# Prologue rework: routing by halves, alternating partition halves for the shift stage, and the residual update moved behind the group pipeline

A Trainium2 kernel in raw Bass, reviewed for correctness before it was run.

## The reference

~~~python
import numpy as np
import jax
import jax.numpy as jnp
def _softmax(x, axis=-1):
    return jax.nn.softmax(x, axis=axis)
def _gelu(x):
    return jax.nn.gelu(x, approximate=True)
def _silu(x):
    return jax.nn.silu(x)
def _sigmoid(x):
    return jax.nn.sigmoid(x)
def _layernorm(x, axis=-1, eps=1e-05):
    m = jnp.mean(x, axis=axis, keepdims=True)
    v = jnp.var(x, axis=axis, keepdims=True)
    return (x - m) / jnp.sqrt(v + eps)
def _scatter_add(tgt, idx, src, axis=0):
    return tgt.at[idx].add(src)
def _segment_sum(src, seg, n):
    return jax.ops.segment_sum(src, seg, n)
kernel_name = 'mk_prb_d1_jaxref_r8_9a9192'
def setup_inputs(seed: int=0):
    np.random.seed(seed)
    _w = jnp.asarray
    def _L0_attn_setup():
        import jax, jax.numpy as jnp
        import numpy as np
        import math
        HID_DIM = 128
        NUM_HEADS = 8
        QK_DIM = HID_DIM // 8
        key = jax.random.key(seed)
        ks = jax.random.split(key, 7)
        B, M, C = (4, 256, HID_DIM)
        gain = math.sqrt(2.0)
        def xavier(k, fan_in, fan_out):
            std = gain * math.sqrt(2.0 / (fan_in + fan_out))
            a = math.sqrt(3.0) * std
            return jax.random.uniform(k, (fan_out, fan_in), jnp.float32, -a, a)
        x = jax.random.normal(ks[0], (B, M, C), jnp.float32)
        Wq = xavier(ks[1], C, QK_DIM)
        Wk = xavier(ks[2], C, QK_DIM)
        Wv = xavier(ks[3], C, C)
        bq = jnp.zeros((QK_DIM,), jnp.float32)
        bk = jnp.zeros((QK_DIM,), jnp.float32)
        bv = jnp.zeros((C,), jnp.float32)
        gamma = jnp.zeros((1,), jnp.float32)
        return {'x': x, 'Wq': Wq, 'bq': bq, 'Wk': Wk, 'bk': bk, 'Wv': Wv, 'bv': bv, 'gamma': gamma}
    _L0_attn_in = _L0_attn_setup()
    def _L0_ffn_setup():
        import math
        import jax, jax.numpy as jnp
        import numpy as np
        B, S, H = (4, 512, 128)
        FFN = 512
        E = 16
        N_ZERO, N_COPY, N_CONST = (1, 1, 2)
        MLP_START = N_ZERO + N_COPY + N_CONST
        E_MLP = E - MLP_START
        TOP_K = 2
        CAP_FACTOR = 1.0
        EPS = 1e-05
        def _rmsnorm(x, w, eps):
            return x * jax.lax.rsqrt(jnp.mean(x * x, axis=-1, keepdims=True) + eps) * w
        key = jax.random.key(seed)
        ks = jax.random.split(key, 6)
        std = jnp.float32(0.02)
        return {'x': jax.random.normal(ks[0], (B, S, H), jnp.float32), 'norm_weight': jnp.ones((H,), jnp.float32), 'router_weight': jax.random.normal(ks[1], (E, H), jnp.float32) * std, 'router_bias': jnp.zeros((E,), jnp.float32), 'fc1_weight': jax.random.normal(ks[2], (E_MLP, FFN, H), jnp.float32) * std, 'fc1_bias': jnp.zeros((E_MLP, FFN), jnp.float32), 'fc2_weight': jax.random.normal(ks[3], (E_MLP, H, FFN), jnp.float32) * std, 'fc2_bias': jnp.zeros((E_MLP, H), jnp.float32), 'constant_vectors': jax.random.normal(ks[4], (N_CONST, H), jnp.float32) * std}
    _L0_ffn_in = _L0_ffn_setup()
    _d = {'L0_attn_x': _L0_attn_in['x'], 'L0_attn_Wq': _L0_attn_in['Wq'], 'L0_attn_bq': _L0_attn_in['bq'], 'L0_attn_Wk': _L0_attn_in['Wk'], 'L0_attn_bk': _L0_attn_in['bk'], 'L0_attn_Wv': _L0_attn_in['Wv'], 'L0_attn_bv': _L0_attn_in['bv'], 'L0_attn_gamma': _L0_attn_in['gamma'], 'L0_ffn_norm_weight': _L0_ffn_in['norm_weight'], 'L0_ffn_router_weight': _L0_ffn_in['router_weight'], 'L0_ffn_router_bias': _L0_ffn_in['router_bias'], 'L0_ffn_fc1_weight': _L0_ffn_in['fc1_weight'], 'L0_ffn_fc1_bias': _L0_ffn_in['fc1_bias'], 'L0_ffn_fc2_weight': _L0_ffn_in['fc2_weight'], 'L0_ffn_fc2_bias': _L0_ffn_in['fc2_bias'], 'L0_ffn_constant_vectors': _L0_ffn_in['constant_vectors']}
    _x0 = _d['L0_attn_x']
    _d['L0_attn_x'] = jax.random.normal(jax.random.fold_in(jax.random.key(seed), 1), (8, 1024, 128), dtype=_x0.dtype)
    del _x0
    return _d
def reference(L0_attn_x, L0_attn_Wq, L0_attn_bq, L0_attn_Wk, L0_attn_bk, L0_attn_Wv, L0_attn_bv, L0_attn_gamma, L0_ffn_norm_weight, L0_ffn_router_weight, L0_ffn_router_bias, L0_ffn_fc1_weight, L0_ffn_fc1_bias, L0_ffn_fc2_weight, L0_ffn_fc2_bias, L0_ffn_constant_vectors):
    def _L0_attn_ref(x, Wq, bq, Wk, bk, Wv, bv, gamma):
        import jax, jax.numpy as jnp
        import numpy as np
        import math
        HID_DIM = 128
        NUM_HEADS = 8
        QK_DIM = HID_DIM // 8
        B, M, C = x.shape
        H = NUM_HEADS
        dqk = QK_DIM // H
        dv = C // H
        q = (x @ Wq.T + bq).reshape(B, M, H, dqk)
        k = (x @ Wk.T + bk).reshape(B, M, H, dqk)
        v = (x @ Wv.T + bv).reshape(B, M, H, dv)
        scores = jnp.einsum('bmhd,bnhd->bhmn', q, k) / math.sqrt(dqk)
        scores = jnp.where(scores >= 0, scores, 0.2 * scores)
        beta = jax.nn.softmax(scores, axis=-1)
        out = jnp.einsum('bhmn,bnhd->bmhd', beta, v).reshape(B, M, C)
        return gamma * out + x
    def _L0_ffn_ref(x, norm_weight, router_weight, router_bias, fc1_weight, fc1_bias, fc2_weight, fc2_bias, constant_vectors):
        import math
        import jax, jax.numpy as jnp
        import numpy as np
        B, S, H = (4, 512, 128)
        FFN = 512
        E = 16
        N_ZERO, N_COPY, N_CONST = (1, 1, 2)
        MLP_START = N_ZERO + N_COPY + N_CONST
        E_MLP = E - MLP_START
        TOP_K = 2
        CAP_FACTOR = 1.0
        EPS = 1e-05
        def _rmsnorm(x, w, eps):
            return x * jax.lax.rsqrt(jnp.mean(x * x, axis=-1, keepdims=True) + eps) * w
        Bsz, Sl, Hd = x.shape
        N = Bsz * Sl
        CAP = int(math.ceil(CAP_FACTOR * N * TOP_K / E))
        x_flat = x.reshape(N, Hd)
        xn = _rmsnorm(x_flat, norm_weight, EPS)
        logits = xn @ router_weight.T + router_bias
        probs = jax.nn.softmax(logits, axis=-1)
        gate_vals, expert_idx = jax.lax.top_k(probs, TOP_K)
        e_flat = expert_idx.reshape(-1)
        g_flat = gate_vals.reshape(-1)
        oh = jax.nn.one_hot(e_flat, E, dtype=jnp.int32)
        pos = jnp.sum(jnp.cumsum(oh, axis=0) * oh, axis=-1) - 1
        keep = pos < CAP
        slot = jnp.clip(pos, 0, CAP - 1)
        tok = jnp.repeat(jnp.arange(N), TOP_K)
        contrib = xn[tok] * keep[:, None].astype(x.dtype)
        dispatch = jnp.zeros((E, CAP, Hd), x.dtype).at[e_flat, slot].add(contrib)
        out_zero = jnp.zeros((N_ZERO, CAP, Hd), x.dtype)
        out_copy = dispatch[N_ZERO:N_ZERO + N_COPY]
        out_const = jnp.broadcast_to(constant_vectors[:, None, :], (N_CONST, CAP, Hd))
        dm = dispatch[MLP_START:]
        h = jnp.einsum('ech,efh->ecf', dm, fc1_weight) + fc1_bias[:, None, :]
        h = jax.nn.gelu(h, approximate=False)
        out_mlp = jnp.einsum('ecf,ehf->ech', h, fc2_weight) + fc2_bias[:, None, :]
        expert_out = jnp.concatenate([out_zero, out_copy, out_const, out_mlp], axis=0)
        gathered = expert_out[e_flat, slot]
        w = g_flat * keep.astype(g_flat.dtype)
        combined = (gathered * w[:, None]).reshape(N, TOP_K, Hd).sum(axis=1)
        gate_sums = w.reshape(N, TOP_K).sum(axis=1, keepdims=True)
        out = combined / jnp.where(gate_sums > 0, gate_sums, 1.0)
        return out.reshape(Bsz, Sl, Hd)
    x = L0_attn_x
    xn = _layernorm(x, axis=-1)
    x = x + _L0_attn_ref(xn, L0_attn_Wq, L0_attn_bq, L0_attn_Wk, L0_attn_bk, L0_attn_Wv, L0_attn_bv, L0_attn_gamma) + _L0_ffn_ref(xn, L0_ffn_norm_weight, L0_ffn_router_weight, L0_ffn_router_bias, L0_ffn_fc1_weight, L0_ffn_fc1_bias, L0_ffn_fc2_weight, L0_ffn_fc2_bias, L0_ffn_constant_vectors)
    return x
_drawn_inputs = setup_inputs
def setup_inputs(seed=0):
    import zlib
    import numpy as np
    out = dict(_drawn_inputs(seed))
    spreads = {'L0_attn_bq': (0.0, 0.1),
     'L0_attn_bk': (0.0, 0.1),
     'L0_attn_bv': (0.0, 0.1),
     'L0_ffn_norm_weight': (1.0, 0.2),
     'L0_ffn_router_bias': (0.0, 0.1),
     'L0_ffn_fc1_bias': (0.0, 0.8),
     'L0_ffn_fc2_bias': (0.0, 0.276)}
    factors = {'L0_ffn_fc1_weight': 3.545, 'L0_ffn_fc2_weight': 3.194, 'L0_ffn_constant_vectors': 21.822}
    for name, (base, spread) in spreads.items():
        noise = np.random.default_rng([zlib.crc32(name.encode()), seed]).standard_normal(out[name].shape)
        drawn = base * np.exp(spread * noise) if base else spread * noise
        out[name] = jnp.asarray(drawn.astype(out[name].dtype))
    for name, factor in factors.items():
        out[name] = (out[name] * factor).astype(out[name].dtype)
    return out
~~~

## The kernel before

This version passed the check below.

Parts that the change does not touch are left out, as marked.

~~~python
from contextlib import ExitStack
import concourse.bass as bass
from concourse import mybir
F32 = mybir.dt.float32
BF16 = mybir.dt.bfloat16
I32 = mybir.dt.int32
ALU = mybir.AluOpType
ACT = mybir.ActivationFunctionType
AX = mybir.AxisListType
P = 128
B, M, C = 8, 1024, 128
T = B * M
NT = T // P
TB = M // P
H, DV, DQ = 8, 16, 2
HG = 4
NHG = H // HG
GT = 4
LAGS = 6
ROUTE = 2
GW = GT * P
HALF = 512
QP = H * DQ
KROW = 64
HP = 32
PROWS = KROW + 3 * QP
NPROD = 3 * 3 * DQ
NROW = NPROD + 1
TILE = 64
ONES = TILE - 2
DIRS = 16
E, E_MLP, FFN = 16, 12, 512
FC = FFN // P
CAP = T * 2 // E
SLOTS = E_MLP * CAP
ST = CAP // P
SKIP = float(1 << 20)
BELOW = 1e30
EPS = 1e-5
SLOPE = 0.2
BH = 3
STORES = ((0,), (1,), (2, 3), (4, 5), (6, 7))
NG = T // P // 2
TAKEN = 1
NQ = M // HALF
PAIRS = HG // 2
NPB = NHG * NQ
UP = TB * PAIRS
NUB = NPB * UP
RING = 3
AHEAD = 2
BUFS = 4
GB = 2
EVAC = 4
TURN = 6
DENOM = 12
FINISH = 13
C_ID, C_TRI, C_KDIR, C_PDIR, C_RDIR, C_BO = 0, 128, 256, 384, 512, 640
C_DESC, C_SCALE, NCONST = 672, 688, 689
# ... lines 60 to 84 left out
def build(nc, x, consts, w_qk, b_qk, w_vr, b_v, r_b, n_w, n_w_row, w1t, b1, w2t, b2, cvec, gamma, out):
    parts_dram = nc.dram_tensor("parts_dram", [2, NROW * H, T], BF16, kind="Internal").ap()
    disp = nc.dram_tensor("disp", [SLOTS, C], F32, kind="Internal").ap()
    eout = nc.dram_tensor("eout", [SLOTS, C], F32, kind="Internal").ap()
    with ExitStack() as ctx:
        def sb(name, shape, dt=F32):
            return ctx.enter_context(nc.sbuf_tensor(name, shape, dt))
        def sem(name):
            return ctx.enter_context(nc.semaphore(name))
# ... lines 94 to 102 left out
        bvg = sb("bvg", [P, C])
        rb = sb("rb", [P, E])
        nw = sb("nw", [P, 1])
        nwr = sb("nwr", [P, C])
# ... lines 107 to 109 left out
        onesb = sb("onesb", [P, P], BF16)
        bst = sb("bst", [P, NT, 6])
        st = sb("st", [P, 8, NT])
        (mean, var, rstd, r2, s4, s5, s6, s7) = (st[:, k, :] for k in range(8))
        y_scale, y_bias = s6, s4
        xs = sb("xs", [P, 2, GT, C])
        parts = sb("parts", [P, 2, 3, GW], BF16)
        hat1 = sb("hat1", [P, GW], BF16)
        hat = sb("hat", [P, 2, GW], BF16)
        kmax2 = sb("kmax2", [P, 2])
        kmax = sb("kmax", [P, 1])
        bok = sb("bok", [P, HP], BF16)
        ub = sb("ub", [2 * HP, GW])
        shift = sb("shift", [2 * HP, GW], BF16)
        kz = sb("kz", [P, NHG, PAIRS, M], BF16)
        q2 = sb("q2", [P, NHG, M], BF16)
        w1 = sb("w1", [P, 4 * FFN])
        vp = sb("vp", [P, NHG, TB, HG, 32])
        pr = sb("pr", [P, BUFS, HG, HALF])
        ot = sb("ot", [P, 2, HALF])
        rg = sb("rg", [P, GT, HG])
        att = sb("att", [P, 2, GT, HG, DV])
        rowones = sb("rowones", [1, M], BF16)
        ef = pr[:].rearrange("p k g m -> p (k g m)").rearrange("p (a m) -> p a m", m=M)
        xnt, v32 = (ef[:, 4 + k, :].rearrange("p (u m) -> p u m", u=2) for k in range(2))
        rem = ot
        lg = sb("lg", [P, NT, E])
        idx = sb("idx", [P, 2, NT], I32)
        idxs = sb("idxs", [P, 2, TB], I32)
        co = sb("co", [P, 5, NT])
        pflat = parts[:].rearrange("p u k m -> p (u k m)").bitcast(F32)
        rt = [ef[:, k, :] for k in range(2 * HG)]
        ex = rt[1]
        rbf = [rt[k // 2].bitcast(BF16)[:, (k % 2) * NT * E:(k % 2 + 1) * NT * E] for k in range(4 * HG)]
        oh1, oh2, rank_of, reset, cnt, incl = rbf[4:10]
        prod = rt[5], rt[6]
        small = rt[7].rearrange("p (k t) -> p k t", t=NT)
        top, total, inv, total2 = (small[:, k, :] for k in range(4))
        second = total2
        gate, rank, at, keep, tmp = (small[:, k:k + 2, :] for k in (4, 6, 8, 10, 12))
        rank_b = small[:, 14, :].bitcast(BF16).rearrange("p (k t) -> p k t", k=2)
        hs, dt_, yo = ef[:, 0:4, :], ef[:, 4, :], ef[:, 7, :]
        dd = [xs[:].rearrange("p u t c -> p (u t c)"), ef[:, 5, :]]
        b2s = pflat[:, 0:2 * C].rearrange("p (u c) -> p u c", c=C)
        g1 = xs[:].rearrange("p u (t k) c -> p u t k c", k=2)
        ps = ctx.enter_context(nc.psum_tensor("ps", [P, 8, HALF], F32))
        ps_t, ps_qk, ps_v, ps_p = ps[:, 0, :], ps[:, 1, :], ps[:, 2:4, :], ps[:, 6:8, :]
        ps_ku, ps_u = ps[:, 4, :], ps[0:2 * HP, 5, :]
        ring = [ps[:, 2 * k:2 * k + 2, :] for k in range(RING)]
        acc = [ps[:, 2 * RING + k, :] for k in range(2)]
        ps_acc = ps[:, 6:8, :]
        names = ("x_in0 x_in1 x_in2 x_in3 x_in4 x_in5 x_in6 x_in7 w_in zero_in const_rdy bns stat_d stat_a stat_rdy "
                 "xn_rdy tr_rdy xnt_rdy qk_rdy proj_rdy "
                 "v_rdy y_upd hi_rdy rem_rdy mid_rdy lo_rdy xn2_rdy v_evac lg_rdy parts_out0 parts_out1 dir_rdy ext_rdy "
                 "kmax_rdy bok_rdy hat1_rdy hat_rdy u_rdy ub_rdy shift_rdy shift_out0 shift_out1 "
                 "qz_init weighted gate_rdy row_step route max_rdy off_rdy reset_rdy r_exp cnt_rdy pos_rdy ztile init_rdy kz_init "
                 "ld0 ld1 vp_rdy s1 relu s2 exps pv acc_evac o_rdy rg_rdy att_rdy y_att "
                 "scat staged pool_step carry "
                 "ed0 ed1 etr edt fc1 gel fc2 yo_rdy yo_out gath0 gath1 comb final").split()
        S = {n: sem(n) for n in names}
        block = ctx.enter_context(nc.Block())
        DV1 = DV + 1
        NLOAD = 16 * 3 * HG
        GS = 2 * NT
        def wait_done(engine, name, count):
            if not (isinstance(count, int) and count <= 0):
                engine.wait_ge(S[name], count)
        def groups(step):
            def locate(n):
                def at(lag):
                    m = n - lag
                    return (m // 2, m % 2, m) if 0 <= m < 2 * B else None
                return at
            for n in range(2 * B + LAGS):
                step(locate(n))
        ONE = 1
        FROM_ONE = ("gel", "yo_rdy", "yo_out")
        CO0 = 2
        def unit_of(i):
            p, n = divmod(i, UP)
            return p, p // NQ % NHG, p % NQ, n // PAIRS, n % PAIRS
        def pass_at(b, hg, qh):
            return (b * NHG + hg) * NQ + qh
        @block.sync
        def _(sp):
            for b in range(B):
                sp.dma_start(y[:, bass.ts(b, TB), :],
                             x[bass.ts(b, M), :].rearrange("(t p) c -> p t c", p=P)).then_inc(S[f"x_in{b}"], 16)
            sp.wait_ge(S["init_rdy"], 1)
            sp.wait_ge(S["ztile"], 1)
            sp.wait_ge(S["qz_init"], 1)
            for hg in range(NHG):
                for g in range(HG):
                    r = TILE * (g // PAIRS) + ONES + g % PAIRS
                    sp.dma_start(kz[r:r + 1, hg, g % PAIRS, :], rowones[:]).then_inc(S["kz_init"], 16)
            for e in range(E_MLP):
                sp.dma_start(disp[e * CAP:(e + 1) * CAP, :].rearrange("(p j) c -> p (j c)", p=P),
                             ef[:, 3, :]).then_inc(S["zero_in"], 16)
            def store_parts(at):
                if at(0):
                    b, u, n = at(0)
                    cols = bass.ds(b * M + u * GW, GW)
                    sp.wait_ge(S["lo_rdy"], n + 1)
                    sp.dma_start(parts_dram[0, 0:NPROD * H, cols].rearrange("(i p) t -> p i t", i=3),
                                 parts[0:3 * QP, u, :, :]).then_inc(S[f"parts_out{u}"], 16)
                    for i in range(3):
                        r = i * 3 * QP
                        sp.dma_start(parts_dram[1, r:r + 3 * QP, cols].rearrange("(x p) t -> p x t", x=3),
                                     parts[KROW + i * QP:KROW + (i + 1) * QP, u, :, :]).then_inc(S[f"parts_out{u}"], 16)
                if at(5):
                    b, u, n = at(5)
                    if u == 1:
                        sp.wait_ge(S["shift_rdy"], b + 1)
                        for v in range(2):
                            sp.dma_start(parts_dram[0, NPROD * H:NROW * H, bass.ds(b * M + v * GW, GW)],
                                         shift[HP * v:HP * v + H, :]).then_inc(S[f"shift_out{v}"], 16)
            groups(store_parts)
            for u in range(2):
                sp.wait_ge(S[f"parts_out{u}"], 64 * B)
                sp.wait_ge(S[f"shift_out{u}"], 16 * B)
            sp.wait_ge(S["kz_init"], 16 * NHG * HG)
            def load_operands(b, hg):
                if b > 0:
                    sp.wait_ge(S["s2"], UP * (pass_at(b - 1, hg, NQ - 1) + 1))
                for g in range(HG):
                    h = hg * HG + g
                    tok = bass.ts(b, M)
                    krows = parts_dram[1, :, tok].rearrange("(r h) t -> h r t", h=H)[h]
                    qrows = parts_dram[0, :, tok].rearrange("(r h) t -> h r t", h=H)[h]
# ... lines 239 to 243 left out
            def store_sequence(s):
# ... lines 245 to 247 left out
                sp.dma_start(out[bass.ts(s, M), :].rearrange("(t p) c -> p t c", p=P),
                             y[:, bass.ts(s, TB), :]).then_inc(S["final"], 16)
            for b in range(BH):
                for hg in range(NHG):
# ... lines 252 to 284 left out
        def _(pool):
# ... lines 286 to 291 left out
            pool.memset(q2[:].rearrange("p a m -> p (a m)").bitcast(F32), 0.0).then_inc(S["qz_init"], 1)
            def prologue(at):
                if at(1):
                    b, u, n = at(1)
                    pool.wait_ge(S["hi_rdy"], n + 1)
                    wait_done(pool, "lo_rdy", n - 1)
                    pool.tensor_tensor(rem[0:PROWS, u, :], v32[0:PROWS, u, :], parts[0:PROWS, u, 0, :],
                                       ALU.subtract).then_inc(S["rem_rdy"], 1)
                if at(1):
                    b, u, n = at(1)
                    pool.wait_ge(S["mid_rdy"], n + 1)
                    pool.tensor_tensor(parts[0:PROWS, u, 2, :], rem[0:PROWS, u, :], parts[0:PROWS, u, 1, :],
                                       ALU.subtract).then_inc(S["lo_rdy"], 1)
            groups(prologue)
            pool.wait_ge(S["zero_in"], 16 * E_MLP)
            restarts = reset.rearrange("p (e t) -> p e t", t=NT)
            pool.memset(restarts[:, :, 1:NT], 1.0)
            pool.memset(restarts[:, :, 0:1], 0.0).then_inc(S["reset_rdy"], 1)
            pool.wait_ge(S["v_evac"], 2 * B)
            pool.wait_ge(S["y_upd"], 2 * B)
            pool.wait_ge(S["xn2_rdy"], 2 * B)
            pool.wait_ge(S["zero_in"], 16 * E_MLP)
            def value_rows(b, hg):
                if b > 0:
                    pool.wait_ge(S["pv"], TB * (pass_at(b - 1, hg, NQ - 1) + 1))
                pool.tensor_copy(vp[:, hg, :, :, 0:DV1],
                                 va[:, bass.ts(b, TB), hg * HG:(hg + 1) * HG, :]).then_inc(S["vp_rdy"], 1)
            def add_attention(p):
                b, hg, qh = p // NPB, p // NQ % NHG, p % NQ
                pool.wait_ge(S["att_rdy"], p + 1)
                ys = y[:, bass.ds(b * TB + qh * GT, GT), hg * HG * DV:(hg + 1) * HG * DV]
                pool.tensor_tensor(ys, ys, att[:, p % 2, :, :, :].rearrange("p t g d -> p t (g d)"),
                                   ALU.add).then_inc(S["y_att"], 1)
            def stage(s, count):
                pool.tensor_copy(idxs[:], idx[:, :, bass.ds(s * TB, TB)]).then_inc(S["staged"], 1)
                pool.wait_ge(S["staged"], count)
                pool.sem_inc(S["carry"], 1)
# ... lines 329 to 361 left out
            def combine(g, added):
# ... lines 363 to 372 left out
                for c in range(2):
                    pool.wait_ge(S["weighted"], 2 * g + 1 + c)
                    pool.sem_inc(S["carry"], 1)
                    pool.tensor_tensor(yt, yt, rows[:, :, c, :], ALU.add).then_inc(S["comb" if c else "weighted"], 1)
            def gather(p):
                mine = share(p, BH * NPB, B * NPB, NG)
# ... lines 379 to 398 left out
            def settle(p):
                if p >= BH * NPB:
                    done = share(p + 1, BH * NPB, B * NPB, NG)
                    pool.wait_ge(S["comb"], CO0 + (NG if done.stop == NG else max(done.stop - 1, 0)))
                add_attention(p)
            value_rows(0, 0)
# ... lines 405 to 425 left out
            with pool.Fori(0, B) as b:
# ... lines 427 to 429 left out
                for k in range(3):
                    weight = co[:, 2 + k, tiles].unsqueeze(2).broadcast_to([P, TB, C])
                    what = xb if k == 0 else cv[:, k - 1, :].unsqueeze(1).broadcast_to([P, TB, C])
                    pool.tensor_tensor(xb, what, weight, ALU.mult).then_inc(S["pool_step"], 1)
                    pool.wait_ge(S["pool_step"], 7 * b + 2 * k + 1)
                    pool.sem_inc(S["carry"], 1)
                    pool.tensor_tensor(yb, yb, xb, ALU.add).then_inc(S["pool_step"], 1)
                    pool.wait_ge(S["pool_step"], 7 * b + 2 * k + 2)
                    pool.sem_inc(S["carry"], 1)
                pool.tensor_tensor(yb, yb, bvg[:].unsqueeze(1).broadcast_to([P, TB, C]), ALU.add
                                   ).then_inc(S["pool_step"], 1)
            pool.wait_ge(S["yo_out"], ONE + 16 * E_MLP)
            attention(BH, B, gather)
        @block.scalar
        def _(act):
            for dst, src in ((cst[:], consts), (wqk[:], w_qk), (bqk[0:PROWS, :], b_qk), (wvr[:], w_vr),
                             (bvg[:], b_v.partition_broadcast(P)), (rb[:], r_b.partition_broadcast(P)), (nw[:], n_w),
                             (nwr[:], n_w_row.partition_broadcast(P)), (gam[:], gamma.partition_broadcast(P)),
                             (cv[:], cvec.partition_broadcast(P))):
# ... lines 449 to 455 left out
            def prologue(at):
                if at(3):
                    b, u, n = at(3)
                    act.wait_ge(S["dir_rdy"], n + 1)
                    wait_done(act, "hat_rdy", n)
                    act.activation(hat1[:], ps_p[:, 0, :], ACT.Relu).then_inc(S["hat1_rdy"], 1)
                if at(6):
                    b, u, n = at(6)
                    if u == 1:
                        act.wait_ge(S["u_rdy"], n + 1)
                        wait_done(act, "shift_rdy", b)
                        act.copy(ub[:], ps_u).then_inc(S["ub_rdy"], 1)
                if at(1):
                    b, u, n = at(1)
                    act.wait_ge(S["qk_rdy"], n + 1)
                    wait_done(act, "rem_rdy", n - 1)
                    act.activation(v32[0:PROWS, u, :], ps_qk[0:PROWS, :], ACT.Identity, bias=bqk[0:PROWS, 0:1],
                                   scale=cst[0:PROWS, C_SCALE:C_SCALE + 1]).then_inc(S["v_rdy"], 1)
                    act.wait_ge(S["v_rdy"], n + 1)
                    wait_done(act, f"parts_out{u}", 64 * b)
                    wait_done(act, "dir_rdy", n - 1)
                    act.copy(parts[0:PROWS, u, 0, :], v32[0:PROWS, u, :]).then_inc(S["hi_rdy"], 1)
                    act.wait_ge(S["proj_rdy"], n + 1)
                    for half in range(2):
                        last = act.mul(va[:, bass.ds(b * TB + u * GT + 2 * half, 2), :, 0:DV],
                                       ps_v[:, half, :].rearrange("p (t c) -> p t c", t=2)[:, :, 0:C]
                                       .rearrange("p t (h d) -> p t h d", h=H), gam[:, 0:1])
                    last.then_inc(S["v_evac"], 1)
                if at(0):
                    b, u, n = at(0)
                    act.wait_ge(S["tr_rdy"], n + 1)
                    wait_done(act, "proj_rdy", n - 1)
                    act.copy(xnt[:, u, :], ps_t).then_inc(S["xnt_rdy"], 1)
                    for t in range(GT):
                        tt = bass.ds(b * TB + u * GT + t, 1)
                        yt = y[:, tt, :].rearrange("p a c -> p (a c)")
                        last = act.activation(yt, yt, ACT.Identity, scale=y_scale[:, tt], bias=y_bias[:, tt])
                    last.then_inc(S["y_upd"], 1)
                if at(1):
                    b, u, n = at(1)
                    act.wait_ge(S["rem_rdy"], n + 1)
                    act.copy(parts[0:PROWS, u, 1, :], rem[0:PROWS, u, :]).then_inc(S["mid_rdy"], 1)
            def expert_exponentials():
                act.wait_ge(S["off_rdy"], B)
                act.activation(gate[:, 1, :], inv, ACT.Exp).then_inc(S["r_exp"], 1)
            groups(prologue)
            expert_exponentials()
            act.wait_ge(S["gate_rdy"], 1)
            def evacuate(p):
                act.wait_ge(S["pv"], TB * (p + 1))
                wait_done(act, "o_rdy", p - 1)
                act.copy(ot[:, p % 2, :], acc[p % 2]).then_inc(S["acc_evac"], 1)
            def exponentials(i):
                p, hg, qh, kc, pair = unit_of(i)
                c = i // PAIRS
                act.wait_ge(S["s2"], i + 1)
                if pair == 0:
                    wait_done(act, "pv", c - BUFS + 1)
                act.activation(pr[:, c % BUFS, 2 * pair:2 * pair + 2, :], ring[i % RING], ACT.Exp, scale=SLOPE
                               ).then_inc(S["exps"], 1)
            def attention(b0, b1):
                first, end = b0 * NUB, b1 * NUB
                for i in range(first, end):
                    if i % UP == EVAC and i > first + UP:
                        evacuate(i // UP - 1)
                    if i == (BUFS - 1) * PAIRS:
                        act.wait_ge(S["route"], 1)
                    if i == BH * NUB:
                        act.wait_ge(S["yo_out"], ONE + 16 * E_MLP)
                    exponentials(i)
                evacuate(end // UP - 1)
            attention(0, BH)
            def take_turned(e):
                for half in range(2):
                    act.wait_ge(S["etr"], 2 * e + half + 1)
                    act.copy(dt_[:, half * HALF:(half + 1) * HALF], ps[:, half, :]).then_inc(S["edt"], 1)
            def expert(e, u, last):
                for n in range(2 * FC):
                    half, f = n // FC, n % FC
                    act.wait_ge(S["fc1"], 2 * FC * e + n + 1)
                    act.activation(hs[:, f, half * HALF:(half + 1) * HALF], ps[:, 2 + n % 4, :], ACT.Gelu,
                                   bias=b1s[:, u, f:f + 1]).then_inc(S["gel"], 1)
                if not last:
                    take_turned(e + 1)
            take_turned(0)
            with act.Fori(0, E_MLP // 2 - 1) as k:
                for u in range(2):
                    expert(2 * k + u, u, False)
            for u in range(2):
                expert(E_MLP - 2 + u, u, u == 1)
            attention(BH, B)
        @block.tensor
        def _(pe):
            pe.wait_ge(S["const_rdy"], 4)
            pe.wait_ge(S["init_rdy"], 1)
            def prologue(at):
                if at(5):
                    b, u, n = at(5)
                    pe.wait_ge(S["hat_rdy"], n + 1)
                    pe.wait_ge(S["bok_rdy"], b + 1)
                    wait_done(pe, "shift_rdy", b)
                    pe.matmul(ps_u[HP * u:HP * u + HP, :], bok[:], hat[:, u, :], start=True, stop=True,
                              tile_position=(0, HP * u)).then_inc(S["u_rdy"], 1)
                if at(1):
                    b, u, n = at(1)
                    pe.wait_ge(S["xnt_rdy"], n + 1)
                    wait_done(pe, "v_rdy", n)
                    pe.matmul(ps_qk[0:PROWS, :], wqk[:], xnt[:, u, :], start=True, stop=True).then_inc(S["qk_rdy"], 1)
                    wait_done(pe, "v_evac", n)
                    wait_done(pe, "lg_rdy", n)
                    for t in range(GT):
                        last = pe.matmul(ps_v[:, t // 2, (t % 2) * 256:(t % 2) * 256 + C + E],
                                         xnt[:, u, t * P:(t + 1) * P], wvr[:], start=True, stop=True)
                    last.then_inc(S["proj_rdy"], 1)
                if at(0):
                    b, u, n = at(0)
                    pe.wait_ge(S["xn_rdy"], n + 1)
                    wait_done(pe, "xnt_rdy", n)
                    for t in range(GT):
                        last = pe.transpose(ps_t[:, t * P:(t + 1) * P], xs[:, u, t, :], ident)
                    last.then_inc(S["tr_rdy"], 1)
# ... lines 577 to 611 left out
            def values(c, half):
# ... lines 613 to 616 left out
                if kc == 0 and half == 0:
                    if p == 0:
                        pe.wait_ge(S["gate_rdy"], 1)
                    if p == BH * NPB:
                        pe.wait_ge(S["yo_rdy"], ONE + E_MLP)
                    pe.wait_ge(S["vp_rdy"], p // NQ + 1)
                    wait_done(pe, "att_rdy", p - 1)
# ... lines 624 to 661 left out
            def expert(e, u, last):
                pe.wait_ge(S["edt"], 2 * (e + 1))
                for n in range(2 * FC):
                    half, f = n // FC, n % FC
                    pe.wait_ge(S["gel"], ONE + 2 * FC * e + max(n - 3, 0))
                    if n == 2:
                        pe.wait_ge(S["att_rdy"], NPB * BH)
                    pe.matmul(ps[:, 2 + n % 4, :], w1[:, 2 * u * FFN + f * P:2 * u * FFN + (f + 1) * P],
                              dt_[:, half * HALF:(half + 1) * HALF], start=True, stop=True).then_inc(S["fc1"], 1)
                pe.wait_ge(S["yo_rdy"], ONE + e)
                for half in range(2):
# ... lines 673 to 686 left out
            for u in range(2):
                expert(E_MLP - 2 + u, u, u == 1)
            pe.wait_ge(S["gel"], ONE + 8 * E_MLP)
            attention(BH, B)
        @block.vector
        def _(dve):
            step = [0]
            stat = S["bns"]
            def link(ins):
                step[0] += 1
                ins.then_inc(stat, 1)
                dve.wait_ge(stat, step[0])
            for name in FROM_ONE:
                dve.sem_inc(S[name], ONE)
# ... lines 701 to 706 left out
            dve.wait_ge(S["w_in"], 16 * 10)
            dve.tensor_copy(cbf[:], cst[:, 0:C_SCALE]).then_inc(S["const_rdy"], 1)
            dve.tensor_scalar(wvr[:, C:C + E], wvr[:, C:C + E], nw[:, 0:1], None, ALU.mult
                              ).then_inc(S["const_rdy"], 1)
            dve.tensor_scalar(bqk[0:PROWS, :], bqk[0:PROWS, :], cst[0:PROWS, C_SCALE:C_SCALE + 1], None, ALU.mult
                              ).then_inc(S["const_rdy"], 1)
            dve.tensor_scalar(bvg[:], bvg[:], gam[:, 0:1], None, ALU.mult).then_inc(S["const_rdy"], 1)
            me, se, mo, so = (bst[:, :, k] for k in (1, 2, 4, 5))
            link(dve.tensor_tensor(mean, me, mo, ALU.add))
            link(dve.tensor_tensor(s6, me, mo, ALU.subtract))
            link(dve.tensor_tensor(var, se, so, ALU.add))
            link(dve.tensor_tensor(s6, s6, s6, ALU.mult))
            link(dve.tensor_scalar(mean, mean, 0.5, None, ALU.mult))
            link(dve.tensor_scalar(var, var, 1.0 / C, None, ALU.mult))
            link(dve.scalar_tensor_tensor(out=var, in0=s6, scalar=0.25, in1=var, op0=ALU.mult, op1=ALU.add))
            dve.tensor_scalar(s4, var, EPS, None, ALU.add).then_inc(S["stat_d"], 1)
            dve.wait_ge(S["stat_a"], 1)
            link(dve.reciprocal(rstd, rstd))
            dve.tensor_scalar(y_scale, rstd, 1.0, None, ALU.add).then_inc(S["stat_rdy"], 1)
            dve.scalar_tensor_tensor(out=y_bias, in0=mean, scalar=-1.0, in1=rstd, op0=ALU.mult, op1=ALU.mult
                                     ).then_inc(S["stat_rdy"], 1)
            link(dve.tensor_tensor(s7, var, rstd, ALU.mult))
            link(dve.tensor_tensor(s7, s7, rstd, ALU.mult))
            dve.tensor_scalar(s5, s7, EPS, None, ALU.add).then_inc(S["stat_d"], 1)
            dve.wait_ge(S["stat_a"], 2)
            dve.reciprocal(r2, r2).then_inc(S["stat_rdy"], 1)
            dve.wait_ge(S["stat_rdy"], 3)
            def tiles_of(v):
                return v.rearrange("p (t e) -> p t e", e=E)
            onehot = oh1, oh2
            descb = cbf[:, C_DESC:C_DESC + E].unsqueeze(1).broadcast_to([P, TB, E])
            def route(b):
                tiles = bass.ts(b, TB)
                def rows(v):
                    return tiles_of(v)[:, tiles, :]
                def per_tile(v):
                    return v[:, tiles].unsqueeze(2).broadcast_to([P, TB, E])
                def first_of_equals(k, value, largest):
                    link(dve.tensor_tensor(rows(rank_of), value, per_tile(largest), ALU.is_equal))
                    link(dve.tensor_tensor(rows(rank_of), rows(rank_of), descb, ALU.mult))
                    link(dve.tensor_reduce(rank[:, k, tiles], rows(rank_of), AX.X, ALU.max))
                    link(dve.tensor_copy(rank_b[:, k, tiles], rank[:, k, tiles]))
                    link(dve.tensor_tensor(rows(onehot[k]), rows(rank_of), per_tile(rank_b[:, k, :]), ALU.is_equal))
                logits = lg[:, tiles, :]
                dve.wait_ge(S["lg_rdy"], 2 * (b + 1))
                if b == 0:
                    dve.wait_ge(S["zero_in"], 16 * E_MLP)
                link(dve.tensor_tensor(logits, logits, rb[:].unsqueeze(1).broadcast_to([P, TB, E]), ALU.add))
                link(dve.tensor_reduce(top[:, tiles], logits, AX.X, ALU.max))
                first_of_equals(0, logits, top)
                link(dve.scalar_tensor_tensor(out=rows(ex), in0=rows(oh1), scalar=-BELOW, in1=logits,
                                              op0=ALU.mult, op1=ALU.add))
                link(dve.tensor_reduce(second[:, tiles], rows(ex), AX.X, ALU.max))
                dve.tensor_tensor(inv[:, tiles], second[:, tiles], top[:, tiles], ALU.subtract
                                  ).then_inc(S["off_rdy"], 1)
                first_of_equals(1, rows(ex), second)
            def prologue(at):
                if at(0):
                    b, u, n = at(0)
                    wait_done(dve, "tr_rdy", n - 1)
                    wait_done(dve, "xn2_rdy", n - 1)
                    for t in range(GT):
                        tt = bass.ds(b * TB + u * GT + t, 1)
                        last = dve.tensor_scalar(xs[:, u, t, :], y[:, tt, :].rearrange("p a c -> p (a c)"),
                                                 mean[:, tt], rstd[:, tt], ALU.subtract, ALU.mult)
                    last.then_inc(S["xn_rdy"], 1)
                if at(6):
                    b, u, n = at(6)
                    if u == 1:
                        dve.wait_ge(S["ub_rdy"], b + 1)
                        for v in range(2):
                            wait_done(dve, f"shift_out{v}", 16 * b)
                        dve.scalar_tensor_tensor(out=shift[:], in0=ps_u, scalar=1.0 / SLOPE, in1=ub[:],
                                                 op0=ALU.mult, op1=ALU.max).then_inc(S["shift_rdy"], 1)
                if at(3):
                    b, u, n = at(3)
                    dve.wait_ge(S["dir_rdy"], n + 1)
                    wait_done(dve, "kmax_rdy", b)
                    dve.tensor_reduce(kmax2[:, u:u + 1], ps_ku, AX.X, ALU.max).then_inc(S["ext_rdy"], 1)
                    dve.wait_ge(S["hat1_rdy"], n + 1)
                    wait_done(dve, "u_rdy", n - 1)
                    dve.scalar_tensor_tensor(out=hat[:, u, :], in0=ps_p[:, 1, :], scalar=0.0, in1=hat1[:],
                                             op0=ALU.max, op1=ALU.min).then_inc(S["hat_rdy"], 1)
                    if u == 1:
                        dve.wait_ge(S["ext_rdy"], n + 1)
                        dve.tensor_tensor(kmax[:], kmax2[:, 0:1], kmax2[:, 1:2], ALU.max).then_inc(S["kmax_rdy"], 1)
                        dve.wait_ge(S["kmax_rdy"], b + 1)
                        wait_done(dve, "u_rdy", 2 * b)
                        dve.tensor_scalar(bok[:], cbf[:, C_BO:C_BO + HP], kmax[:, 0:1], None, ALU.mult
                                          ).then_inc(S["bok_rdy"], 1)
                if at(1):
                    b, u, n = at(1)
                    tiles = bass.ds(b * TB + u * GT, GT)
                    dve.wait_ge(S["proj_rdy"], n + 1)
                    dve.wait_ge(S["v_evac"], n + 1)
                    dve.tensor_tensor(lg[:, tiles, :].rearrange("p (a t) e -> p a t e", a=2),
                                      ps_v.rearrange("p a (t c) -> p a t c", t=2)[:, :, :, C:C + E],
                                      r2[:, tiles].rearrange("p (a t) -> p a t", a=2).unsqueeze(3)
                                      .broadcast_to([P, 2, 2, E]), ALU.mult).then_inc(S["lg_rdy"], 1)
                if at(0):
                    b, u, n = at(0)
                    dve.wait_ge(S["xn_rdy"], n + 1)
                    for t in range(GT):
                        tt = bass.ds(b * TB + u * GT + t, 1)
                        last = dve.scalar_tensor_tensor(out=xn2[:, tt, :].rearrange("p a c -> p (a c)"),
                                                        in0=xs[:, u, t, :], scalar=r2[:, tt], in1=nwr[:],
                                                        op0=ALU.mult, op1=ALU.mult)
                    last.then_inc(S["xn2_rdy"], 1)
                if at(ROUTE):
                    b, u, n = at(ROUTE)
                    if u == 1:
                        route(b)
            dve.memset(gate[:, 0, :], 1.0)
            groups(prologue)
            dve.tensor_tensor(cnt.rearrange("p (e t) -> p e t", t=NT), oh1.rearrange("p (t e) -> p e t", e=E),
                              oh2.rearrange("p (t e) -> p e t", e=E), ALU.add).then_inc(S["cnt_rdy"], 1)
            dve.wait_ge(S["cnt_rdy"], 1)
            dve.wait_ge(S["reset_rdy"], 1)
            dve.tensor_tensor_scan(incl, reset, cnt, 0.0, ALU.mult, ALU.add).then_inc(S["cnt_rdy"], 1)
            dve.wait_ge(S["pos_rdy"], 1)
            pos = ps_acc.rearrange("p a m -> p (a m)").rearrange("p (e t) -> p t e", t=NT)
            for k in range(2):
                dve.tensor_tensor(tiles_of(prod[k]), pos, tiles_of(onehot[k]), ALU.mult).then_inc(stat, 1)
                step[0] += 1
            dve.wait_ge(stat, step[0])
            for k in range(2):
                last = dve.tensor_reduce(at[:, k, :], tiles_of(prod[k]), AX.X, ALU.add)
            link(last)
            link(dve.tensor_scalar(keep, at, float(CAP), None, ALU.is_lt))
            dve.wait_ge(S["r_exp"], 1)
            link(dve.tensor_tensor(gate, gate, keep, ALU.mult))
            link(dve.tensor_tensor(total, gate[:, 0, :], gate[:, 1, :], ALU.add))
            link(dve.tensor_scalar(inv, total, 0.0, None, ALU.is_le))
            link(dve.tensor_tensor(total2, total, inv, ALU.add))
            link(dve.reciprocal(inv, total2))
            dve.tensor_tensor(gate, gate, inv.unsqueeze(1).broadcast_to([P, 2, NT]), ALU.mult).then_inc(S["gate_rdy"], 1)
            def turned(p):
                return acc[p % 2].rearrange("p (t g c) -> p t g c", g=HG, c=32)
# ... lines 845 to 853 left out
            def attention(b0, b1):
                first, end = b0 * NUB, b1 * NUB
                for i in range(first, end):
# ... lines 857 to 862 left out
                    s = ring[i % RING]
                    dve.tensor_scalar(s, s, 0.0, 1.0 / SLOPE - 1.0, ALU.max, ALU.mult).then_inc(S["relu"], 1)
                denominators(end // UP - 1)
                finish(end // UP - 1)
# ... lines 867 to 877 left out
_INS = ("x", "consts", "w_qk", "b_qk", "w_vr", "b_v", "r_b", "n_w", "n_w_row", "w1t", "b1", "w2t", "b2", "cvec",
        "gamma")
def layouts(i):
# ... lines 881 to 884 left out
    for n, width in (("W", C), ("b", 1)):
        r = np.zeros((PROWS, width), np.float32)
        r[0:3 * QP] = np.tile(q[n], (3, 1))
        r[KROW:] = np.tile(k[n], (3, 1))
# ... lines 889 to 906 left out
def kernel(**inputs):
# ... lines 908 to 913 left out
    for name in _INS:
        v = np.ascontiguousarray(laid[name])
        arrays[f"in_{name}"] = v
        args.append(nc.dram_tensor(f"in_{name}", v.shape, mybir.dt.from_np(v.dtype), kind="ExternalInput").ap())
    out = nc.dram_tensor("out", [T, C], F32, kind="ExternalOutput").ap()
# ... lines 919 to 922 left out
~~~

## The change

The change shortens the prologue's critical path. Expert routing now runs on two halves of 32 tiles instead of eight batches of 8, spread between pipeline steps by `meanwhile`, so VectorE issues fewer and larger instructions. The shift stage (`ps_u`, `ub`, `shift`) alternates between partitions 0–63 and 64–127 by batch parity, so PE, ScalarE and VectorE may run one batch further apart. ScalarE's in-place update of `y` leaves the group pipeline and runs afterwards, once per batch, around the routing exponential.

~~~diff
--- before.py
+++ after.py
@@ -16,9 +16,8 @@
 HG = 4
 NHG = H // HG
 GT = 4
 LAGS = 6
-ROUTE = 2
 GW = GT * P
 HALF = 512
 QP = H * DQ
 KROW = 64
@@ -118,10 +117,10 @@
         hat = sb("hat", [P, 2, GW], BF16)
         kmax2 = sb("kmax2", [P, 2])
         kmax = sb("kmax", [P, 1])
         bok = sb("bok", [P, HP], BF16)
-        ub = sb("ub", [2 * HP, GW])
-        shift = sb("shift", [2 * HP, GW], BF16)
+        ub = sb("ub", [P, GW])
+        shift = sb("shift", [P, GW], BF16)
         kz = sb("kz", [P, NHG, PAIRS, M], BF16)
         q2 = sb("q2", [P, NHG, M], BF16)
         w1 = sb("w1", [P, 4 * FFN])
         vp = sb("vp", [P, NHG, TB, HG, 32])
@@ -153,9 +152,9 @@
         b2s = pflat[:, 0:2 * C].rearrange("p (u c) -> p u c", c=C)
         g1 = xs[:].rearrange("p u (t k) c -> p u t k c", k=2)
         ps = ctx.enter_context(nc.psum_tensor("ps", [P, 8, HALF], F32))
         ps_t, ps_qk, ps_v, ps_p = ps[:, 0, :], ps[:, 1, :], ps[:, 2:4, :], ps[:, 6:8, :]
-        ps_ku, ps_u = ps[:, 4, :], ps[0:2 * HP, 5, :]
+        ps_ku, ps_u = ps[:, 4, :], ps[:, 5, :]
         ring = [ps[:, 2 * k:2 * k + 2, :] for k in range(RING)]
         acc = [ps[:, 2 * RING + k, :] for k in range(2)]
         ps_acc = ps[:, 6:8, :]
         names = ("x_in0 x_in1 x_in2 x_in3 x_in4 x_in5 x_in6 x_in7 w_in zero_in const_rdy bns stat_d stat_a stat_rdy "
@@ -173,16 +172,20 @@
         GS = 2 * NT
         def wait_done(engine, name, count):
             if not (isinstance(count, int) and count <= 0):
                 engine.wait_ge(S[name], count)
-        def groups(step):
+        def groups(step, meanwhile={}):
             def locate(n):
                 def at(lag):
                     m = n - lag
                     return (m // 2, m % 2, m) if 0 <= m < 2 * B else None
                 return at
             for n in range(2 * B + LAGS):
                 step(locate(n))
+                if n in meanwhile:
+                    meanwhile[n]()
+        def shift_rows(b):
+            return slice(2 * HP * (b % 2), 2 * HP * (b % 2) + 2 * HP)
         ONE = 1
         FROM_ONE = ("gel", "yo_rdy", "yo_out")
         CO0 = 2
         def unit_of(i):
@@ -221,9 +224,9 @@
                     if u == 1:
                         sp.wait_ge(S["shift_rdy"], b + 1)
                         for v in range(2):
                             sp.dma_start(parts_dram[0, NPROD * H:NROW * H, bass.ds(b * M + v * GW, GW)],
-                                         shift[HP * v:HP * v + H, :]).then_inc(S[f"shift_out{v}"], 16)
+                                         shift[2 * HP * (b % 2) + HP * v:2 * HP * (b % 2) + HP * v + H, :]).then_inc(S[f"shift_out{v}"], 16)
             groups(store_parts)
             for u in range(2):
                 sp.wait_ge(S[f"parts_out{u}"], 64 * B)
                 sp.wait_ge(S[f"shift_out{u}"], 16 * B)
@@ -307,9 +310,9 @@
             restarts = reset.rearrange("p (e t) -> p e t", t=NT)
             pool.memset(restarts[:, :, 1:NT], 1.0)
             pool.memset(restarts[:, :, 0:1], 0.0).then_inc(S["reset_rdy"], 1)
             pool.wait_ge(S["v_evac"], 2 * B)
-            pool.wait_ge(S["y_upd"], 2 * B)
+            pool.wait_ge(S["y_upd"], B)
             pool.wait_ge(S["xn2_rdy"], 2 * B)
             pool.wait_ge(S["zero_in"], 16 * E_MLP)
             def value_rows(b, hg):
                 if b > 0:
@@ -462,10 +465,10 @@
                 if at(6):
                     b, u, n = at(6)
                     if u == 1:
                         act.wait_ge(S["u_rdy"], n + 1)
-                        wait_done(act, "shift_rdy", b)
-                        act.copy(ub[:], ps_u).then_inc(S["ub_rdy"], 1)
+                        wait_done(act, "shift_rdy", b - 1)
+                        act.copy(ub[shift_rows(b), :], ps_u[shift_rows(b), :]).then_inc(S["ub_rdy"], 1)
                 if at(1):
                     b, u, n = at(1)
                     act.wait_ge(S["qk_rdy"], n + 1)
                     wait_done(act, "rem_rdy", n - 1)
@@ -485,22 +488,25 @@
                     b, u, n = at(0)
                     act.wait_ge(S["tr_rdy"], n + 1)
                     wait_done(act, "proj_rdy", n - 1)
                     act.copy(xnt[:, u, :], ps_t).then_inc(S["xnt_rdy"], 1)
-                    for t in range(GT):
-                        tt = bass.ds(b * TB + u * GT + t, 1)
-                        yt = y[:, tt, :].rearrange("p a c -> p (a c)")
-                        last = act.activation(yt, yt, ACT.Identity, scale=y_scale[:, tt], bias=y_bias[:, tt])
-                    last.then_inc(S["y_upd"], 1)
                 if at(1):
                     b, u, n = at(1)
                     act.wait_ge(S["rem_rdy"], n + 1)
                     act.copy(parts[0:PROWS, u, 1, :], rem[0:PROWS, u, :]).then_inc(S["mid_rdy"], 1)
             def expert_exponentials():
-                act.wait_ge(S["off_rdy"], B)
+                act.wait_ge(S["off_rdy"], 2)
                 act.activation(gate[:, 1, :], inv, ACT.Exp).then_inc(S["r_exp"], 1)
+            def residual(b):
+                for t in range(b * TB, (b + 1) * TB):
+                    last = act.activation(y[:, t, :], y[:, t, :], ACT.Identity, scale=y_scale[:, t:t + 1],
+                                          bias=y_bias[:, t:t + 1])
+                last.then_inc(S["y_upd"], 1)
             groups(prologue)
-            expert_exponentials()
+            for b in range(B):
+                residual(b)
+                if b == B - 3:
+                    expert_exponentials()
             act.wait_ge(S["gate_rdy"], 1)
             def evacuate(p):
                 act.wait_ge(S["pv"], TB * (p + 1))
                 wait_done(act, "o_rdy", p - 1)
@@ -552,11 +558,12 @@
                 if at(5):
                     b, u, n = at(5)
                     pe.wait_ge(S["hat_rdy"], n + 1)
                     pe.wait_ge(S["bok_rdy"], b + 1)
-                    wait_done(pe, "shift_rdy", b)
-                    pe.matmul(ps_u[HP * u:HP * u + HP, :], bok[:], hat[:, u, :], start=True, stop=True,
-                              tile_position=(0, HP * u)).then_inc(S["u_rdy"], 1)
+                    wait_done(pe, "shift_rdy", b - 1)
+                    r = 2 * HP * (b % 2) + HP * u
+                    pe.matmul(ps_u[r:r + HP, :], bok[:], hat[:, u, :], start=True, stop=True,
+                              tile_position=(0, r)).then_inc(S["u_rdy"], 1)
                 if at(1):
                     b, u, n = at(1)
                     pe.wait_ge(S["xnt_rdy"], n + 1)
                     wait_done(pe, "v_rdy", n)
@@ -730,37 +737,8 @@
             dve.tensor_scalar(s5, s7, EPS, None, ALU.add).then_inc(S["stat_d"], 1)
             dve.wait_ge(S["stat_a"], 2)
             dve.reciprocal(r2, r2).then_inc(S["stat_rdy"], 1)
             dve.wait_ge(S["stat_rdy"], 3)
-            def tiles_of(v):
-                return v.rearrange("p (t e) -> p t e", e=E)
-            onehot = oh1, oh2
-            descb = cbf[:, C_DESC:C_DESC + E].unsqueeze(1).broadcast_to([P, TB, E])
-            def route(b):
-                tiles = bass.ts(b, TB)
-                def rows(v):
-                    return tiles_of(v)[:, tiles, :]
-                def per_tile(v):
-                    return v[:, tiles].unsqueeze(2).broadcast_to([P, TB, E])
-                def first_of_equals(k, value, largest):
-                    link(dve.tensor_tensor(rows(rank_of), value, per_tile(largest), ALU.is_equal))
-                    link(dve.tensor_tensor(rows(rank_of), rows(rank_of), descb, ALU.mult))
-                    link(dve.tensor_reduce(rank[:, k, tiles], rows(rank_of), AX.X, ALU.max))
-                    link(dve.tensor_copy(rank_b[:, k, tiles], rank[:, k, tiles]))
-                    link(dve.tensor_tensor(rows(onehot[k]), rows(rank_of), per_tile(rank_b[:, k, :]), ALU.is_equal))
-                logits = lg[:, tiles, :]
-                dve.wait_ge(S["lg_rdy"], 2 * (b + 1))
-                if b == 0:
-                    dve.wait_ge(S["zero_in"], 16 * E_MLP)
-                link(dve.tensor_tensor(logits, logits, rb[:].unsqueeze(1).broadcast_to([P, TB, E]), ALU.add))
-                link(dve.tensor_reduce(top[:, tiles], logits, AX.X, ALU.max))
-                first_of_equals(0, logits, top)
-                link(dve.scalar_tensor_tensor(out=rows(ex), in0=rows(oh1), scalar=-BELOW, in1=logits,
-                                              op0=ALU.mult, op1=ALU.add))
-                link(dve.tensor_reduce(second[:, tiles], rows(ex), AX.X, ALU.max))
-                dve.tensor_tensor(inv[:, tiles], second[:, tiles], top[:, tiles], ALU.subtract
-                                  ).then_inc(S["off_rdy"], 1)
-                first_of_equals(1, rows(ex), second)
             def prologue(at):
                 if at(0):
                     b, u, n = at(0)
                     wait_done(dve, "tr_rdy", n - 1)
@@ -774,10 +752,11 @@
                     b, u, n = at(6)
                     if u == 1:
                         dve.wait_ge(S["ub_rdy"], b + 1)
                         for v in range(2):
-                            wait_done(dve, f"shift_out{v}", 16 * b)
-                        dve.scalar_tensor_tensor(out=shift[:], in0=ps_u, scalar=1.0 / SLOPE, in1=ub[:],
+                            wait_done(dve, f"shift_out{v}", 16 * (b - 1))
+                        rows = shift_rows(b)
+                        dve.scalar_tensor_tensor(out=shift[rows, :], in0=ps_u[rows, :], scalar=1.0 / SLOPE, in1=ub[rows, :],
                                                  op0=ALU.mult, op1=ALU.max).then_inc(S["shift_rdy"], 1)
                 if at(3):
                     b, u, n = at(3)
                     dve.wait_ge(S["dir_rdy"], n + 1)
@@ -811,14 +790,45 @@
                         last = dve.scalar_tensor_tensor(out=xn2[:, tt, :].rearrange("p a c -> p (a c)"),
                                                         in0=xs[:, u, t, :], scalar=r2[:, tt], in1=nwr[:],
                                                         op0=ALU.mult, op1=ALU.mult)
                     last.then_inc(S["xn2_rdy"], 1)
-                if at(ROUTE):
-                    b, u, n = at(ROUTE)
-                    if u == 1:
-                        route(b)
+            def tiles_of(v):
+                return v.rearrange("p (t e) -> p t e", e=E)
+            onehot = oh1, oh2
+            NH = NT // 2
+            descb = cbf[:, C_DESC:C_DESC + E].unsqueeze(1).broadcast_to([P, NH, E])
+            def half_of(k):
+                return slice(k * NH, (k + 1) * NH)
+            def rows(v, k):
+                return tiles_of(v)[:, half_of(k), :]
+            def per_tile(v, k):
+                return v[:, half_of(k)].unsqueeze(2).broadcast_to([P, NH, E])
+            def first_of_equals(c, k, value, largest):
+                ranks = rows(rank_of, k)
+                link(dve.tensor_tensor(ranks, value, per_tile(largest, k), ALU.is_equal))
+                link(dve.tensor_tensor(ranks, ranks, descb, ALU.mult))
+                link(dve.tensor_reduce(rank[:, c, half_of(k)], ranks, AX.X, ALU.max))
+                link(dve.tensor_copy(rank_b[:, c, half_of(k)], rank[:, c, half_of(k)]))
+                link(dve.tensor_tensor(rows(onehot[c], k), ranks, per_tile(rank_b[:, c, :], k), ALU.is_equal))
+            def first_choice(k):
+                logits = lg[:, half_of(k), :]
+                dve.wait_ge(S["zero_in"], 16 * E_MLP)
+                dve.wait_ge(S["lg_rdy"], B * (k + 1))
+                link(dve.tensor_tensor(logits, logits, rb[:].unsqueeze(1).broadcast_to([P, NH, E]), ALU.add))
+                link(dve.tensor_reduce(top[:, half_of(k)], logits, AX.X, ALU.max))
+                first_of_equals(0, k, logits, top)
+            def second_value(k):
+                link(dve.scalar_tensor_tensor(out=rows(ex, k), in0=rows(oh1, k), scalar=-BELOW,
+                                              in1=lg[:, half_of(k), :], op0=ALU.mult, op1=ALU.add))
+                link(dve.tensor_reduce(second[:, half_of(k)], rows(ex, k), AX.X, ALU.max))
+                dve.tensor_tensor(inv[:, half_of(k)], second[:, half_of(k)], top[:, half_of(k)], ALU.subtract
+                                  ).then_inc(S["off_rdy"], 1)
+            def second_choice(k):
+                first_of_equals(1, k, rows(ex, k), second)
             dve.memset(gate[:, 0, :], 1.0)
-            groups(prologue)
+            groups(prologue, {B + 1: lambda: first_choice(0), B + 3: lambda: second_value(0),
+                              B + 4: lambda: second_choice(0), 2 * B: lambda: first_choice(1),
+                              2 * B + 2: lambda: second_value(1), 2 * B + 3: lambda: second_choice(1)})
             dve.tensor_tensor(cnt.rearrange("p (e t) -> p e t", t=NT), oh1.rearrange("p (t e) -> p e t", e=E),
                               oh2.rearrange("p (t e) -> p e t", e=E), ALU.add).then_inc(S["cnt_rdy"], 1)
             dve.wait_ge(S["cnt_rdy"], 1)
             dve.wait_ge(S["reset_rdy"], 1)
~~~

## The check

The check is the build for the chip, then a run in the instruction-level simulator with its race detector on. The run must end, and the outputs must be finite and agree with the reference within bounds. The ways it can end:

A. it passes
B. a data race: two accesses to the same memory (SBUF, PSUM or DRAM) that nothing orders, a PSUM bank conflict among them
C. a semaphore race: a wait that different increments can meet, or an increment or clear that is not ordered with a wait and can change what the wait sees
D. deadlock or hang: instructions wait on each other for ever, whether the build finds the cycle, the simulator stops, or the run times out
E. NaN or inf turns up in an output or on the way
F. wrong values: finite, but they differ from the reference by more than the check allows
G. a read of memory that was never written or still holds another tile's data, or an access out of bounds
H. the build refuses the kernel: no space, an operand or instruction that the hardware rules do not allow, or a check of the builder such as low-precision accumulation
I. the chip stops the program with an error

## The review, before the run

**Shift stage, engine side.** Batch b uses rows 64·(b%2) onward, so it must wait for batch b-2.
- PE's `wait_done(pe, "shift_rdy", b - 1)` means shifts 0..b-2 are finished. VectorE increments this semaphore in order, so the count is exact.
- ScalarE's `wait_done(act, "shift_rdy", b - 1)` protects `ub` in the same way.
- `ub_rdy` at b+1 covers VectorE's reads of `ps_u` and `ub`, because ScalarE had waited for `u_rdy` first.
- `hat` and `bok` keep their old waits.

**Shift stage, DMA side (least trusted).** VectorE overwrites `shift[rows, :]` after `wait_done(dve, f"shift_out{v}", 16 * (b - 1))`. Before, it waited for `16 * b`, which was every store issued so far. Take b = 2 and v = 0.
- SP issues store 0 after `shift_rdy` reaches 1 and store 1 after it reaches 2. SP waits for no store completion between them.
- VectorE writes shift 1 with no store wait, since the count is 0. Store 1 can therefore be in flight together with store 0.
- VectorE then waits for `shift_out0 >= 16` before overwriting the half that store 0 reads.
- Both stores add 16 to `shift_out0`. Store 1's increments, or a mix of the two, can meet that wait.

Every later b has the same shape, with stores b-2 and b-1 on one count. The names `shift_out0` and `shift_out1` separate the column halves v, not the batch parity, so they do not help. Being on one SP queue does not order the stores either: the Trainium skill's "DMA: Bandwidth & Descriptors" says completion is not FIFO per issuing engine, and asks for one semaphore per in-flight slot. Elsewhere in the visible code, a DMA wait covers everything issued on its semaphore (`parts_out{u}` at `64 * b`, `zero_in`, `kz_init`), or the semaphore is per slot (`x_in0`..`x_in7`).

**PSUM bank 5.** PE may write one half while ScalarE or VectorE reads the other half, and ScalarE and VectorE may read different halves at once. The quadrants are disjoint (0–1 against 2–3). The skill's "PSUM — Partial Sum Buffer" reports that different quadrants of one bank run clean. A checker working by whole bank would object, so some risk stays with B. Each `start=True` matmul has 32 output partitions and clears bits only in its own quadrant.

**Tile position.** r takes 0, 32, 64 and 96, matching the output's start partition. VectorE's operands all start at partition 0 or 64 together.

**Routing counts.** `NH` is 32 tiles, or 8 groups.
- `first_choice(0)` after step 9 needs `lg_rdy >= 8`; group 7 signals at step 8.
- `first_choice(1)` after step 16 needs 16; group 15 signals in step 16.
- `off_rdy` gets two increments, and ScalarE waits for 2.
- The `rank_of` bytes share `ef[:, 3, :]` with the zero source, and `zero_in` is awaited in full.
- `cnt`, `incl` and `prod` still start only after the prologue has consumed `xnt` and `v32`.
- Dependent steps remain chained by `link`. The local `rows` in `prologue` does not disturb the later function of that name.

**Residual.** After the groups, ScalarE has waited for `tr_rdy` 16, so VectorE has read every `y` tile and the statistics are ready. There are eight `y_upd` increments, and Pool waits for `B` = 8.

**Deadlock.** ScalarE finishes all prologue steps before waiting for `off_rdy`. VectorE's remaining prologue waits are already served by then, and Pool's `reset_rdy` comes before its `y_upd` wait. No cycle was found.

**Shapes, memory, numerics.** `ub` and `shift` gain partitions but no bytes per partition. Every PSUM row read was written by a matmul. The routing arithmetic is unchanged apart from the batch size.

A 11%, B 15%, C 67%, D 2%, E 1%, F 1%, G 1%, H 2%, I 0%.

Forecast: C.

## The result

The version failed with a semaphore race.

~~~text
SemaphoreRace: DVE (I-11421) waits for semaphore $140 shift_out0 >= 16, which can be met by SP (I-119) (incremented it to 16) and also by SP (I-132) (incremented it to 32): on hardware the wait may pass after either.
~~~

## The repair

A later version passed the same check. Against the failing version:

~~~diff
--- before.py
+++ after.py
@@ -747,19 +747,19 @@
                         tt = bass.ds(b * TB + u * GT + t, 1)
                         last = dve.tensor_scalar(xs[:, u, t, :], y[:, tt, :].rearrange("p a c -> p (a c)"),
                                                  mean[:, tt], rstd[:, tt], ALU.subtract, ALU.mult)
                     last.then_inc(S["xn_rdy"], 1)
                 if at(6):
                     b, u, n = at(6)
                     if u == 1:
                         dve.wait_ge(S["ub_rdy"], b + 1)
                         for v in range(2):
-                            wait_done(dve, f"shift_out{v}", 16 * (b - 1))
+                            wait_done(dve, f"shift_out{v}", 16 * b)
                         rows = shift_rows(b)
                         dve.scalar_tensor_tensor(out=shift[rows, :], in0=ps_u[rows, :], scalar=1.0 / SLOPE, in1=ub[rows, :],
                                                  op0=ALU.mult, op1=ALU.max).then_inc(S["shift_rdy"], 1)
                 if at(3):
                     b, u, n = at(3)
                     dve.wait_ge(S["dir_rdy"], n + 1)
                     wait_done(dve, "kmax_rdy", b)
                     dve.tensor_reduce(kmax2[:, u:u + 1], ps_ku, AX.X, ALU.max).then_inc(S["ext_rdy"], 1)
                     dve.wait_ge(S["hat1_rdy"], n + 1)
~~~

## Why

**The fault.** The change gave `shift` two partition halves by batch parity and loosened VectorE's wait before overwriting a half to `wait_done(dve, f"shift_out{v}", 16 * (b - 1))`. The aim fits the data: batch b overwrites the half that store b-2 reads. The semaphore, however, is still one per column half v and is shared by both parities. SP's store ends in `.then_inc(S[f"shift_out{v}"], 16)` for every b.

**Counting out the message.**
- `wait_done` skips counts of 0 or less, so batches 0 and 1 do not wait on `shift_out0`. For b = 2 the count is 16·(2-1) = 16, and no other visible wait on `shift_out0` uses 16. The reported DVE wait is therefore the one for b = 2, v = 0.
- SP stores batch b after `sp.wait_ge(S["shift_rdy"], b + 1)`. VectorE finishes shifts 0 and 1 without any store wait, so `shift_rdy` can reach 2 and SP may issue both stores. SP waits for the completion of neither in between.
- Each store adds 16 to `shift_out0`. The increment to 16 (I-119) is the store of batch 0, and the increment to 32 (I-132) is that of batch 1.

Both stores can already be issued when VectorE waits for 16. The value 16 does not say which of them has completed, and that is what the tool reports. If batch 1's increments satisfy the wait, VectorE writes batch 2 into partitions 0–63 without the count showing that store 0 has stopped reading partitions 0–7. Later batches have the same shape, with stores b-2 and b-1 on one count.

**Why the version before passed.** There the wait was `16 * b`. At b = 1 it asked for 16, and store 1 could not be issued until `shift_rdy` reached 2, which VectorE raises only after that wait. Exactly one store could contribute.

**The repair.** The only line changed is the wait, back to `16 * b`. At b = 2 it asks for 32, the sum of stores 0 and 1. Store 2 cannot add to it, because SP holds that store until `shift_rdy` reaches 3 and VectorE raises that after the wait. The count is met only when every store issued so far on `shift_out{v}` has completed, store b-2 among them. This is a real cure: the overwritten half is known to be free.

**What it costs.** VectorE again waits for store b-1, which reads the other half, so the store side loses the extra batch of overlap. PE and ScalarE keep their looser `shift_rdy` waits at `b - 1`. A repair that keeps the overlap would use one semaphore per v and per parity, each waited at the total already issued on it, with SP's closing waits adapted (not run).

**What has nothing to do with it.** The routing by halves, `meanwhile`, the later residual update, `y_upd` at `B`, the wider `ub`, `shift` and `ps_u`, and the new `tile_position` all stay as they were in the version that passed.

**Not settled.** The message reports which increments can meet the wait. It does not show that any byte was overwritten early in that run, and no speed is shown for either version.

## On a chip

Yes, it could do harm: the Trainium skill's "DMA: Bandwidth & Descriptors" says an HWDGE transfer using k engines posts 16 − k at once, and that two transfers in flight on one semaphore can meet a wait early. Each shift store has 8 partitions on one side and 8 rows on the other, so by that page k is 8 and two issued stores could give 8 + 8 = 16 before any of their data has landed; at b = 6 VectorE could then overwrite rows that store 4 is still reading and put wrong shift values into `parts_dram`. This rests on that page and the code; how often the timing would allow it is not shown.

## The review in hindsight

The review named the cause and the letter. The deciding step was to take b = 2 and v = 0 with real numbers: the wait becomes 16, both store 0 and store 1 may already be issued, and "Both stores add 16 to `shift_out0`." It then closed the two tempting excuses: the 0 and 1 in the names number column halves and not parities, and one SP queue does not order completions. The tool's message matches this count for count, with increments to 16 and to 32.

The review also separated this wait from the `shift_rdy` waits loosened in the same way. Those are raised by one engine in program order, so `b - 1` is exact there, and they survived in the version that passed.

The concern that a checker might work by whole PSUM bank was not borne out: the repaired version keeps the split of bank 5 and passed.

## What to carry to other kernels

When a buffer gains a second slot and its reuse wait is loosened by one trip, check whether the semaphore also became one per slot. A DMA completion semaphore shared by two transfers in flight identifies neither of them; check whether the wait asks for the total of everything that can have been issued on it before the wait passes, with nothing later able to add to it, or whether each slot has its own semaphore. The same loosening can be sound for a semaphore that one compute engine raises in program order, so judge each loosened wait by who increments it.
